# A change to a kernel

A Trainium2 kernel in raw Bass. Each change is traced through the code before it is run; then its result is given, and at the end why.

## The inputs

From the reference program:

~~~python
kernel_name = 'mk_vit_tower_d1_tok_img1024_r4_d5178e'
~~~

The reference program's inputs, by name, type and shape:

~~~text
x: float32 [4, 512, 256, 4]
L0_tok_weight: float32 [256, 4]
L0_tok_weighted_sum: float32 [256, 256]
L0_attn_qkv_w: float32 [768, 256]
L0_attn_qkv_b: float32 [768]
L0_attn_rpb: float32 [16, 25]
L0_attn_proj_w: float32 [256, 256]
L0_attn_proj_b: float32 [256]
L0_ffn_controller: float32 [256, 32, 4]
L0_ffn_f1: float32 [256, 32, 4, 32]
L0_ffn_bias: float32 [32, 4, 32]
L0_ffn_f2: float32 [32, 4, 32, 256]
~~~

## The kernel

This version passes the check below. Parts that the changes do not touch are left out, as marked.

~~~python
from contextlib import ExitStack
import numpy as np
import concourse.bass as bass
from concourse import mybir
F32 = mybir.dt.float32
F32R = mybir.dt.float32r
ALU = mybir.AluOpType
ACT = mybir.ActivationFunctionType
AX = mybir.AxisListType
P = 128
BATCH, SEQ, C, TAPS = 4, 512, 256, 4
TILES = SEQ // P
NT = BATCH * TILES
KIN = C * TAPS
HEADS, HD, WIN = 16, 16, 13
RPB = 2 * WIN - 1
BLK = 16
KEYS = 32
NBLK = SEQ // BLK
MASKED = -1.0e38
EPS = 1e-5
GROUP = 32
NG = BATCH * SEQ // GROUP
EXPERTS, FF = 128, 32
ROUND = 8
X0 = (2, 2)
PREP = (5, 4)
HIGH0 = (4, 3)
SBUF_FROM, SBUF_TO = 2 * 1024, 229344
def key_base(blk):
    return min(max(BLK * blk - 8, 0), SEQ - KEYS)
def neighbourhood(blk, q):
    query = BLK * blk + q
    first = min(max(query - WIN // 2, 0), SEQ - WIN)
    return first - key_base(blk), first - query + WIN - 1
def build(nc, x, w_taps, w_sum, qkv_w, qkv_b, rpb, proj_w, proj_b, controller, f1, f_bias, f2, ties, out):
# ... lines 37 to 40 left out
    v_scratch = nc.dram_tensor("v_scratch", [SEQ, C], F32, kind="Internal").ap()
    tab_scratch = nc.dram_tensor("tab_scratch", [3, 2, BLK, 8, KEYS], F32, kind="Internal").ap()
    with ExitStack() as ctx:
        ctx.enter_context(nc.allow_non_contiguous_dma(reason="small weights and windows"))
        def sem(name):
            return ctx.enter_context(nc.semaphore(name))
        bank = [ctx.enter_context(nc.psum_tensor(f"bank{i}", [P, 512], F32)) for i in range(8)]
        at = [SBUF_FROM]
        def place(name, *shape, dt=F32):
            tensor = nc.alloc_sbuf_tensor_at(name, [P, *shape], dt, offset=at[0])
            at[0] += (4 * int(np.prod(shape)) + 31) // 32 * 32
            assert at[0] <= SBUF_TO, (name, at[0])
            return tensor
# ... lines 54 to 150 left out
        def high_in(b):
            return 5 + 6 * b
        def after(base, n):
            return base[0] + n, base[1] + n
        def jobs_in(b):
            return 5 + 8 * b, 4 + 9 * b, 4 + 8 * b, 2 + 3 * b
        END01, END2, END3, ENDW = 32, 36, 32, 12
        XN_TURNED = 31 + 2
        def perm_job(t):
            return PREP[t % 2] + 31 + t // 2 + (1 if t >= 4 else 0)
        MIX0 = [PREP[0] + END01 + 8, PREP[1] + END01 + 8, END2, END3] + [ENDW + 8 + 2, ENDW + 8 + 2, ENDW + 8, ENDW + 8]
        COMB0 = [n + 4 for n in MIX0]
        @block.sync
        def _(sp):
            def load_x(b, waits):
                for t in range(TILES):
                    if waits is not None:
                        sp.wait_ge(copied[1], waits + t + 1)
                    sp.dma_start(x_sb[:, t, :], x_d[4 * b + t, :, :] if isinstance(b, int) else
                                 x_d[bass.ds(4 * b + t, 1), :, :].rearrange("a p n -> (a p) n")).then_inc(x_loaded[t], 16)
            def spread_kv(b, jw, j2, j3, first):
                for i in (6, 7):
                    sp.wait_ge(copied[i], jw + 1)
                for g in range(4):
                    sp.dma_start(k_bd[32 * g:32 * g + 32, :, g, :], kT[32 * g:32 * g + 32, :, :]).then_inc(k_spread, 16)
                sp.wait_ge(copied[2], j2)
                sp.wait_ge(copied[3], j3)
                if not first:
                    sp.wait_ge(v_spread, 128 * b)
                sp.dma_start(v_scratch.rearrange("(t p) c -> p t c", p=P), v_sb[:, :, :]).then_inc(v_written, 16)
                sp.wait_ge(v_written, 16 * (b + 1))
                for g in range(4):
                    rows = slice(32 * g, 32 * g + 32)
                    inner = bass.AP(v_scratch.tensor, (BLK - 8) * C + 64 * g, [[C, KEYS], [BLK * C, NBLK - 2], [1, 64]])
                    edges = bass.AP(v_scratch.tensor, 64 * g, [[C, KEYS], [(SEQ - KEYS) * C, 2], [1, 64]])
                    v4 = v_bd[rows, :, g, :, :].rearrange("p n a c -> p n (a c)")
                    sp.dma_start(v4[:, 1:NBLK - 1, :], inner).then_inc(v_spread, 16)
                    sp.dma_start(v4[:, 0:NBLK:NBLK - 1, :], edges).then_inc(v_spread, 16)
            sp.dma_start(w_sum_sb[:, :, :], w_sum.rearrange("(o p) i -> p o i", p=P)).then_inc(tok_w_loaded, 16)
            sp.dma_start(w_taps_sb[:, :, :], w_taps.rearrange("(o p) d -> p o d", p=P)).then_inc(tok_w_loaded, 16)
            load_x(0, None)
            sp.dma_start(qkv_sb[:, :, :], qkv_w.rearrange("(r p) c -> p r c", p=P)).then_inc(qkv_w_loaded, 16)
            for r in range(2):
                for a in range(2):
                    sp.dma_start(proj_sb[:, r, a * P:(a + 1) * P].rearrange("p (n d) -> p n d", d=HD),
                                 proj_w[r * P:(r + 1) * P, :].rearrange("p (n a d) -> p a n d", a=2, d=HD)[:, a, :, :]).then_inc(qkv_w_loaded, 16)
            sp.dma_start(f_bias_sb[0:32, :].rearrange("g (j f) -> g j f", j=4),
                         f_bias.rearrange("e s f -> (e s f)").rearrange("(j g f) -> g j f", j=4, g=32)).then_inc(qkv_w_loaded, 16)
            sp.wait_ge(tab_masked, 1)
            sp.dma_start(tab_scratch.rearrange("v a q n r -> (v a q) (n r)"), tab_fill[0:96, :]).then_inc(tab_loaded, 16)
            sp.dma_start(ctl_sb[:, :, :], controller.rearrange("(k p) e s -> p k (e s)", p=P)).then_inc(ctl_loaded, 16)
            sp.dma_start(qkv_bc[:, :], qkv_b.rearrange("(r p) -> p r", p=P)[:, 0:4]).then_inc(vec_loaded, 16)
            for a in range(2):
                sp.dma_start(v_bias[:, :].rearrange("p (g a c) -> p a g c", g=4, a=2)[:, a, :, :],
                             bass.AP(qkv_b.tensor, 2 * C + 128 * a, [[0, P], [32, 4], [1, 32]])).then_inc(vec_loaded, 16)
            sp.dma_start(p_bias[:, :], bass.AP(proj_b.tensor, 0, [[0, P], [1, C]])).then_inc(vec_loaded, 16)
            sp.dma_start(tie[:, :], bass.AP(ties.tensor, 0, [[0, P], [1, GROUP]])).then_inc(vec_loaded, 16)
            sp.wait_ge(tab_loaded, 16)
            runs = 0
            for v, blk in enumerate((0, 1, NBLK - 1)):
                q = 0
                while q < BLK:
                    (r0, s0), n = neighbourhood(blk, q), 1
                    while q + n < BLK and neighbourhood(blk, q + n) == (r0 + n, s0):
                        n += 1
                    row = (v * 2 * BLK + q) * 256 + r0
                    if n == 1:
                        pairs = [(bass.AP(tab_scratch.tensor, row, [[BLK * 256, 2], [KEYS, 8], [1, WIN]]),
                                  bass.AP(rpb.tensor, s0, [[RPB, 2], [2 * RPB, 8], [1, WIN]]))]
                    else:
                        pairs = [(bass.AP(tab_scratch.tensor, row + par * BLK * 256, [[256 + 1, n], [KEYS, 8], [1, WIN]]),
                                  bass.AP(rpb.tensor, par * RPB + s0, [[0, n], [2 * RPB, 8], [1, WIN]])) for par in range(2)]
                    for dst, src in pairs:
                        sp.dma_start(dst, src).then_inc(tab_loaded, 16)
                        runs += 1
                    q += n
            sp.wait_ge(tab_loaded, 16 * (1 + runs))
            for quad in range(4):
                sp.dma_start(bias_tab[:, quad, :], bass.AP(tab_scratch.tensor, 32 * 256, [[0, 4], [256, 32], [1, 256]])).then_inc(tab_spread, 16)
            sp.wait_ge(tab_spread, 64)
            sp.dma_start(bias_tab[0:32, 0, :], bass.AP(tab_scratch.tensor, 0, [[256, 32], [1, 256]])).then_inc(tab_spread, 16)
            sp.dma_start(bias_tab[96:128, 3, :], bass.AP(tab_scratch.tensor, 2 * 32 * 256, [[256, 32], [1, 256]])).then_inc(tab_spread, 16)
            load_x(1, X0[1])
            sp.wait_ge(bd_zeroed, 2)
            spread_kv(0, 0, 4, 4, True)
            with sp.Fori(0, 2) as b:
                j01, j2, j3, jw = jobs_in(b)
                load_x(b + 2, PREP[1] + j01)
                spread_kv(b + 1, jw + 1, j2 + 8, j3 + 8, False)
            j01, j2, j3, jw = jobs_in(2)
            sp.wait_ge(filled[2], j2 + 2)
            sp.wait_ge(filled[3], j3 + 2)
            def load_f1(f1_sb, rounds):
                for rnd in rounds:
                    for k in range(2):
                        sp.dma_start(f1_sb[:, rnd % 2, k, :, :], f1_d.rearrange("p k (j g n) -> p k j g n", j=4, g=4)
                                     [:, k, :, rnd, :]).then_inc(f1_loaded[rnd], 16)
            load_f1(f1_early, (0, 1))
            spread_kv(3, jw + 1, j2 + 8, j3 + 8, False)
            sp.wait_ge(filled[7], ENDW)
            for j in range(4):
                sp.dma_start(f2_sb[32 * j:32 * j + 32, :, :],
                             f2_d.rearrange("(j g f) d -> j f g d", j=4, g=32)[j]).then_inc(f2_loaded, 16)
            sp.wait_ge(perm_done, BATCH)
            sp.wait_ge(h2_kept, BATCH - 1)
            load_f1(f1_late, (2, 3))
            for t in range(NT):
                sp.wait_ge(copied[2 + t % 2], COMB0[2 + t % 2] + t // 2 + 1)
                sp.dma_start(out_d[t], y_sb[:, t % 4, :]).then_inc(y_stored[t % 4], 16)
            for s in range(4):
                sp.wait_ge(y_stored[s], 16 * (NT // 4))
        @block.tensor
        def _(pe):
            def room(i, job):
                if not (isinstance(job, int) and job == 0):
                    pe.wait_ge(copied[i], job)
            def turn4(i, job, sources):
                room(i, job)
                n = 0
                for s in sources:
                    k, m = s.shape[0], int(np.prod(s.shape[1:]))
                    last = nc.tensor.transpose(bank[i][0:m, n:n + k], s, ident[0:k, 0:k])
                    n += k
                last.then_inc(filled[i], 1)
            def products(out, terms):
                passes = [(lh, rh) for lh, ll, rh, rl in terms] + [(lh, rl) for lh, ll, rh, rl in terms] + \
                         [(ll, rh) for lh, ll, rh, rl in terms]
                for n, (lhs, rhs) in enumerate(passes):
                    last = nc.tensor.matmul(out, lhs, rhs, start=(n == 0), stop=(n == len(passes) - 1))
                return last
            def turn_token_weights():
                pe.wait_ge(ident_ready, 1)
                for n in range(4):
                    pe.wait_ge(w_mixed, 2 * (n + 1))
                    turn4(n % 2, n // 2, [w_mix[:, :, :, :].rearrange("p o i d -> p o (i d)")[:, o, k * P:(k + 1) * P]
                                          for k in (2 * n, 2 * n + 1) for o in range(2)])
            def turn_qkv_weights(n):
                pe.wait_ge(qkv_w_loaded, 96)
                turn4(n % 2, X0[n % 2] + TILES + n // 2, [qkv_sb[:, r, k * P:(k + 1) * P] for r in (2 * n, 2 * n + 1) for k in range(2)])
            def turn_x(b, t, base):
                pe.wait_ge(x_loaded[t], 16 * (b + 1))
                for i in range(2):
                    turn4(i, base[i] + t, [x_sb[:, t, (4 * i + k) * P:(4 * i + k + 1) * P] for k in range(4)])
            def token_products(t, base, j2, j3):
                i, j = (2, j2) if t % 2 == 0 else (3, j3)
                pe.wait_ge(copied[0], base[0] + t + 1)
                pe.wait_ge(copied[1], base[1] + t + 1)
                room(i, j + t // 2)
                s = t % 2
                products(bank[i][:, 0:C], [(xT_high[:, s, k, :], xT_low[:, s, k, :], w_tok_high[:, k, :], w_tok_low[:, k, :])
                                           for k in range(8)]).then_inc(filled[i], 1)
            def turn_xn(b, j01, ready, rows=xn, first=0):
                pe.wait_ge(ready, 4 * (b + 1))
                for i in range(2):
                    turn4(i, PREP[i] + j01, [rows[:, first + t, i * P:(i + 1) * P] for t in range(TILES)])
            def wide(r, j01, jw):
                if r == 2:
                    for i in range(2):
                        pe.wait_ge(copied[i], PREP[i] + j01 + 1)
                room(4 + r, jw)
                products(bank[4 + r][:, :], [(w_qkv_high[:, k, r * P:(r + 1) * P], w_qkv_low[:, k, r * P:(r + 1) * P],
                                              xnT_high[:, k, :], xnT_low[:, k, :]) for k in range(2)]).then_inc(filled[4 + r], 1)
            def value_rows(t, j2, j3):
                i, j = (2, j2) if t % 2 == 0 else (3, j3)
                room(i, j + t // 2)
                products(bank[i][:, 0:C], [(xnT_high[:, k, t * P:(t + 1) * P], xnT_low[:, k, t * P:(t + 1) * P],
                                            w_qkv_high[:, k, 2 * C:3 * C], w_qkv_low[:, k, 2 * C:3 * C])
                                           for k in range(2)]).then_inc(filled[i], 1)
            def scores(b, jw, tiles):
# ... lines 320 to 323 left out
                for t in tiles:
# ... lines 325 to 332 left out
                    last.then_inc(filled[4 + t], 1)
            def turn_probs(b, t, j01):
                pe.wait_ge(exp_done, 4 * b + t + 1)
                turn4(t % 2, PREP[t % 2] + j01 + t // 2, [score[:, t, n, :] for n in range(4)])
            def values(b, t, j01, jw):
                pe.wait_ge(copied[t % 2], PREP[t % 2] + j01 + t // 2 + 1)
                if t == 0:
                    pe.wait_ge(v_spread, 128 * (b + 1))
                room(4 + t, jw)
                for n in range(4):
                    for c in range(4):
                        blk, half = 8 * t + 4 * (n // 2) + c, n % 2
                        last = nc.tensor.matmul(bank[4 + t][32 * c:32 * c + 32, n * P:(n + 1) * P],
                                                probT[:, t % 2, n, 32 * c:32 * c + 32], v_bd[:, blk, :, half, :],
                                                start=True, stop=True, tile_position=(0, 32 * c))
                last.then_inc(filled[4 + t], 1)
            def turn_att(b, t, j2):
                pe.wait_ge(att_scaled, 4 * b + t + 1)
                turn4(2, j2 + t, [att[:, t, n, :] for n in range(2)])
            def out_proj(t, j2, j3):
                pe.wait_ge(copied[2], j2 + t + 1)
                room(3, j3 + t)
                for a in range(2):
                    last = nc.tensor.matmul(bank[3][:, 0:C], attT[:, t % 2, a, :], w_proj[:, a, :], start=(a == 0), stop=(a == 1))
                last.then_inc(filled[3], 1)
            def route(b, j01, j2):
                for i in range(2):
                    pe.wait_ge(copied[i], PREP[i] + j01 + 1)
                room(2, j2)
                products(bank[2][:, :], [(ctl_high[:, k, :], ctl_low[:, k, :], xnT_high[:, k, :], xnT_low[:, k, :])
                                         for k in range(2)]).then_inc(filled[2], 1)
            turn_token_weights()
            turn_x(0, 0, X0)
            turn_x(0, 1, X0)
            token_products(0, X0, 0, 0)
            turn_x(0, 2, X0)
            token_products(1, X0, 0, 0)
            turn_x(0, 3, X0)
            token_products(2, X0, 0, 0)
            turn_qkv_weights(0)
            turn_qkv_weights(1)
            token_products(3, X0, 0, 0)
            turn_qkv_weights(2)
            turn4(1, PREP[1] + 3, [proj_sb[:, o, a * P:(a + 1) * P] for a in range(2) for o in range(2)])
            turn4(0, PREP[0] + 3, [f_bias_sb[0:32, :]])
            turn_xn(0, 4, xn_ready)
            for r in (2, 3, 0, 1):
                wide(r, 4, 0)
            for t in range(TILES):
                value_rows(t, 2, 2)
            scores(0, 1, range(TILES))
            with pe.Fori(0, 3) as b:
                j01, j2, j3, jw = jobs_in(b)
                ja, j2a, j3a = j01 + 4, j2 + 2, j3 + 2
                x_jobs = after(PREP, j01)
                turn_x(b + 1, 0, x_jobs)
                turn_x(b + 1, 1, x_jobs)
                token_products(0, x_jobs, j2, j3)
                turn_x(b + 1, 2, x_jobs)
                token_products(1, x_jobs, j2, j3)
                turn_x(b + 1, 3, x_jobs)
                token_products(2, x_jobs, j2, j3)
                turn_probs(b, 0, ja)
                turn_probs(b, 1, ja)
                token_products(3, x_jobs, j2, j3)
                values(b, 0, ja, jw)
                turn_probs(b, 2, ja)
                values(b, 1, ja, jw)
                turn_att(b, 0, j2a)
                turn_probs(b, 3, ja)
                values(b, 2, ja, jw)
                turn_att(b, 1, j2a)
                out_proj(0, j2a, j3a)
                values(b, 3, ja, jw)
                turn_xn(b + 1, ja + 2, xn_ready)
                turn_att(b, 2, j2a)
                out_proj(1, j2a, j3a)
                wide(2, ja + 2, jw + 1)
                turn_att(b, 3, j2a)
                out_proj(2, j2a, j3a)
                wide(3, ja + 2, jw + 1)
                out_proj(3, j2a, j3a)
                wide(0, ja + 2, jw + 1)
                wide(1, ja + 2, jw + 1)
                for t in range(TILES):
                    value_rows(t, j2 + 6, j3 + 6)
                scores(b + 1, jw + 2, (0,))
                turn_xn(b, ja + 3, xn2_ready)
                scores(b + 1, jw + 2, (1, 2))
                route(b, ja + 3, j2 + 8)
                scores(b + 1, jw + 2, (3,))
            turn_probs(3, 0, 29)
            turn_probs(3, 1, 29)
            values(3, 0, 29, 11)
            turn_probs(3, 2, 29)
            values(3, 1, 29, 11)
            turn_att(3, 0, 31)
            turn_probs(3, 3, 29)
            values(3, 2, 29, 11)
            turn_att(3, 1, 31)
            out_proj(0, 31, 28)
            values(3, 3, 29, 11)
            turn_att(3, 2, 31)
            out_proj(1, 31, 28)
            def turn_perm(t):
                if t % TILES == 0:
                    pe.wait_ge(perm_done, t // TILES + 1)
                turn4(t % 2, perm_job(t), [permT[:, t * P:(t + 1) * P]])
            def dispatch(t):
                pe.wait_ge(copied[t % 2], perm_job(t) + 1)
                pe.wait_ge(cur_ready, t + 1)
                for half in range(2):
                    k = 4 + 2 * (t % 2) + half
                    room(k, ENDW + t // 2)
                    cols = slice(half * P, (half + 1) * P)
                    nc.tensor.matmul(bank[k][:, :], x_cur_high[:, t % 4, cols], perm_bd[:, t % 2, :, :], start=True, stop=False)
                    nc.tensor.matmul(bank[k][:, :], x_cur_low[:, t % 4, cols], perm_bd[:, t % 2, :, :],
                                     start=False, stop=True).then_inc(filled[k], 1)
            turn_perm(0)
            turn_att(3, 3, 31)
            out_proj(2, 31, 28)
            turn_perm(1)
            out_proj(3, 31, 28)
            dispatch(0)
            turn_perm(2)
            dispatch(1)
            turn_perm(3)
# ... lines 460 to 493 left out
            def turn_mixed(t):
                for a in range(2):
                    i = 4 * (t % 2) + a
                    turn4(i, COMB0[i] + t // 2, [interT[:, half, 4 * t + c, :] for c in (2 * a, 2 * a + 1) for half in range(2)])
# ... lines 498 to 510 left out
        def weights_qkv(src, parts, n, put):
            view = src.rearrange("p (r k o) -> p r k o", r=2, k=2)
            for r in range(2):
                if n < 2:
                    pick = [w[:, :, (2 * n + r) * P:(2 * n + r + 1) * P] for w in parts]
                    last = put(pick, view[:, r, :, :])
                else:
                    pick = [w[:, :, 2 * C:3 * C].rearrange("p k (g a c) -> p a k g c", g=4, a=2)[:, r, :, :, :] for w in parts]
                    last = put(pick, view[:, r, :, :].rearrange("p k (g c) -> p k g c", g=4))
            return last
# ... lines 521 to 535 left out
        def take_mixed(eng, copy, u, i):
            s = 4 * (u % 2) + i
            eng.wait_ge(filled[s], MIX0[s] + u // 2 + 1)
            dst = interT[:, :, :, 4 * u + i:EXPERTS:32].rearrange("p a g j -> p a j g")
            src = bank[s].rearrange("p (a j g) -> p a j g", a=2, j=4)
            copy(dst, src).then_inc(copied[s], 1)
        def batch_of(tensor, b):
            return tensor[:, bass.ds(4 * b, 4), :]
        def tile_of(tensor, n):
            return tensor[:, bass.ds(n, 1), :].rearrange("p a c -> p (a c)")
        def flat(ap):
            return ap.rearrange("p a b -> p (a b)")
        @block.scalar
        def _(act):
            def take(i, job, dst, src):
                act.wait_ge(filled[i], job + 1)
                nc.scalar.copy(dst, src).then_inc(copied[i], 1)
            def high(i, job, dst):
                act.wait_ge(filled[i], job + 1)
                nc.scalar.copy(dst, bank[i][:, :]).then_inc(high_done[i], 1)
            def take_x(t, base, j2, j3):
                if t >= 2:
                    act.wait_ge(filled[2 + t % 2], (j2, j3)[t % 2] + 1)
                for i in range(2):
                    high(i, base[i] + t, flat(xT_high[:, t % 2, 4 * i:4 * i + 4, :]))
            def exps(b, t):
                act.wait_ge(shifted, 4 * b + t + 1)
                nc.scalar.activation(score[:, t, :, :], score[:, t, :, :], ACT.Exp).then_inc(exp_done, 1)
            def take_xn(j01):
                for i in range(2):
                    high(i, PREP[i] + j01, xnT_high[:, i, :])
            def queries(half, jw):
                act.wait_ge(filled[4 + half], jw + 1)
                for a in range(2):
                    last = nc.scalar.activation(q_eo[:, half, :, a, :], bank[4 + half].rearrange("p (n q) -> p n q", q=BLK), ACT.Identity,
                                                bias=q_bias[:, half, a:a + 1], scale=q_scale[:, a:a + 1])
                last.then_inc(copied[4 + half], 1)
            def probs(t, j01, jw):
                if t >= 2:
                    act.wait_ge(filled[4 + t - 2], jw + 1)
                take(t % 2, PREP[t % 2] + j01 + t // 2, flat(probT[:, t % 2, :, :]), bank[t % 2][:, :])
            def evens(t, jw):
                act.wait_ge(filled[4 + t], jw + 1)
                if t >= 2:
                    act.wait_ge(copied[4 + t - 2], jw + 1)
                nc.scalar.mul(even[:, t % 2, :].rearrange("p (n d) -> p n d", d=HD),
                              bank[4 + t].rearrange("p (n a d) -> p n a d", a=2, d=HD)[:, :, 0, :],
                              parity[:, 0:1]).then_inc(even_done, 1)
            for n in range(4):
                high(n % 2, n // 2, flat(w_tok_high[:, 2 * n:2 * n + 2, :]))
            for t in range(TILES):
                take_x(t, X0, 0, 0)
            for n in range(3):
                act.wait_ge(filled[n % 2], X0[n % 2] + TILES + n // 2 + 1)
                weights_qkv(bank[n % 2], [w_qkv_high], n, lambda dst, src: nc.scalar.copy(dst[0], src)).then_inc(high_done[n % 2], 1)
            take(1, PREP[1] + 3, flat(w_proj[:, :, :]), bank[1][:, :])
            take(0, PREP[0] + 3, f_biasT[:, :], bank[0][:, 0:32])
            act.wait_ge(ctl_loaded, 16)
            nc.scalar.copy(ctl_high[:, :, :], ctl_sb[:, :, :]).then_inc(ctl_high_done, 1)
            take_xn(4)
            act.wait_ge(q_consts, 3)
            queries(0, 0)
            queries(1, 0)
            exps(0, 0)
            exps(0, 1)
            with act.Fori(0, 3) as b:
                j01, j2, j3, jw = jobs_in(b)
                ja = j01 + 4
                take_x(0, after(PREP, j01), j2, j3)
                take_x(1, after(PREP, j01), j2, j3)
                take_x(2, after(PREP, j01), j2, j3)
                exps(b, 2)
                take_x(3, after(PREP, j01), j2, j3)
                probs(0, ja, jw)
                exps(b, 3)
                probs(1, ja, jw)
                evens(0, jw)
                probs(2, ja, jw)
                evens(1, jw)
                probs(3, ja, jw)
                evens(2, jw)
                evens(3, jw)
                take_xn(ja + 2)
                queries(0, jw + 1)
                queries(1, jw + 1)
                take_xn(ja + 3)
                nc.scalar.copy(batch_of(xn2, b), xn[:, :, :]).then_inc(xn2_kept, 1)
                exps(b + 1, 0)
                nc.scalar.copy(batch_of(h, b), h2[:, :, :]).then_inc(h2_kept, 1)
                exps(b + 1, 1)
            probs(0, 29, 11)
            exps(3, 2)
            probs(1, 29, 11)
            exps(3, 3)
            evens(0, 11)
            probs(2, 29, 11)
            evens(1, 11)
            probs(3, 29, 11)
            evens(2, 11)
            evens(3, 11)
            def take_dispatched(s, job, groups):
                for half in range(2):
                    k = 4 + 2 * s + half
                    act.wait_ge(filled[k], ENDW + job + 1)
                    nc.scalar.copy(dispT[:, half, :, groups], bank[k].rearrange("p (c e) -> p e c", c=4)).then_inc(copied[k], 1)
            for t in range(3):
                take_dispatched(t % 2, t // 2, slice(4 * t, 4 * t + 4))
            take_xn(XN_TURNED)
            take_dispatched(1, 1, slice(12, 16))
            with act.Fori(2, NT // 2) as i2:
                for s in range(2):
                    take_dispatched(s, i2, bass.ds(8 * i2 + 4 * s, 4))
            for u in (0, 1):
                spread_inner(act, u, (0, 1), inner_spread_a)
            for u in range(ROUND):
                for i in (0, 2):
                    take_mixed(act, nc.scalar.copy, u, i)
                if u + 2 < ROUND:
                    spread_inner(act, u + 2, (0, 1), inner_spread_a)
            with act.Fori(0, NT // 2) as i2:
                for s in range(2):
                    act.wait_ge(filled[2 + s], COMB0[2 + s] + i2)
                    take(4 * s, COMB0[4 * s] + i2, flat(mixed[:, s, 0:2, :]), bank[4 * s][:, :])
        @block.vector
        def _(dve):
            def low(i, n, dst, high_part):
                dve.wait_ge(high_done[i], n + 1)
                nc.vector.tensor_tensor(dst, bank[i][:, :], high_part.bitcast(F32), ALU.subtract).then_inc(copied[i], 1)
            def take_x(t, base):
                for i in range(2):
                    ks = slice(4 * i, 4 * i + 4)
                    low(i, base[i] + t, flat(xT_low[:, t % 2, ks, :]), flat(xT_high[:, t % 2, ks, :]))
            def keep_h(b, t, j2, j3):
                i, j = (2, j2) if t % 2 == 0 else (3, j3)
                if t == 0 and not (isinstance(b, int) and b == 0):
                    dve.wait_ge(h_biased, 4 * b)
                dve.wait_ge(filled[i], j + t // 2 + 1)
                nc.vector.bn_stats(stat[:, t, :], bank[i][:, 0:C]).then_inc(stat_done, 1)
                nc.vector.tensor_copy(h1[:, t, :], bank[i][:, 0:C]).then_inc(copied[i], 1)
            def variance(b, stats, stats_done, m_v, aggregated, v_eps, added):
                dve.wait_ge(stats_done, 4 * (b + 1))
                nc.vector.memset(v_eps[:, :], EPS).then_inc(aggregated, 1)
                for t in range(TILES):
                    nc.vector.bn_aggr(m_v[:, t, :], stats[:, t, :]).then_inc(aggregated, 1)
                dve.wait_ge(aggregated, 5 * (b + 1))
                nc.vector.tensor_tensor(v_eps[:, :], m_v[:, :, 1], v_eps[:, :], ALU.add).then_inc(added, 1)
            def normalise(b, rows, m_v, inv, inv_ready, done, dst):
                dve.wait_ge(inv_ready, b + 1)
                for t in range(TILES):
                    nc.vector.tensor_scalar(dst[:, t, :], rows[:, t, :], m_v[:, t, 0:1], inv[:, t:t + 1],
                                            ALU.subtract, ALU.mult).then_inc(done, 1)
            def first_variance(b, j2, j3):
                dve.wait_ge(copied[2], j2 + 2)
                dve.wait_ge(copied[3], j3 + 2)
                variance(b, stat, stat_done, mean_var, aggr_done, var_eps, eps_added)
            def first_norm(b):
                normalise(b, h1, mean_var, rstd, rstd_ready, xn_ready, xn)
            def take_xn(n):
                for i in range(2):
                    low(i, HIGH0[i] + n, xnT_low[:, i, :], xnT_high[:, i, :])
            def keys(b, half, jw, first):
                if half == 0 and not first:
                    dve.wait_ge(k_spread, 64 * b)
                    dve.wait_ge(v_written, 16 * b)
                dve.wait_ge(filled[6 + half], jw + 1)
                nc.vector.tensor_scalar(kT[:, half, :], bank[6 + half][:, :], qkv_bc[:, 2 + half:3 + half], None,
                                        ALU.add).then_inc(copied[6 + half], 1)
            def value_rows(t, j2, j3):
                i, j = (2, j2) if t % 2 == 0 else (3, j3)
                dve.wait_ge(filled[i], j + t // 2 + 1)
                nc.vector.tensor_tensor(v_sb[:, t, :], bank[i][:, 0:C], v_bias[:, :], ALU.add).then_inc(copied[i], 1)
            def rows_of(t):
                return score[:, t, :, :].rearrange("p n (g r) -> p (n g) r", r=KEYS)
            def row_maxima(b, t, jw):
                dve.wait_ge(filled[4 + t], jw + 1)
                lo = 0 if t == 0 else 2 if t == 3 else 1
                nc.vector.tensor_tensor(flat(score[:, t, :, :]), bank[4 + t][:, :],
                                        flat(bias_tab[:, lo:lo + 2, :]), ALU.add).then_inc(copied[4 + t], 1)
                dve.wait_ge(copied[4 + t], jw + 1)
                nc.vector.tensor_reduce(row_max[:, t, :], rows_of(t), AX.X, ALU.max).then_inc(max_done, 1)
            def row_sums(b, t):
                dve.wait_ge(exp_done, 4 * b + t + 1)
                nc.vector.tensor_reduce(row_sum[:, t, :], rows_of(t), AX.X, ALU.add).then_inc(sum_done, 1)
                dve.wait_ge(sum_done, 4 * b + t + 1)
                nc.vector.reciprocal(row_inv[:, t, :], row_sum[:, t, :]).then_inc(inv_done, 1)
            def odds(b, t):
                dve.wait_ge(even_done, 4 * b + t + 1)
                nc.vector.scalar_tensor_tensor(
                    out=att[:, t, :, :].rearrange("p n (m d) -> p (n m) d", d=HD),
                    in0=bank[4 + t].rearrange("p (n a d) -> p n a d", a=2, d=HD)[:, :, 1, :], scalar=parity[:, 1:2],
                    in1=even[:, t % 2, :].rearrange("p (n d) -> p n d", d=HD), op0=ALU.mult, op1=ALU.add).then_inc(copied[4 + t], 1)
            def turned(t, j2, j3):
                if t >= 2:
                    dve.wait_ge(filled[3], j3 + t - 2 + 1)
                dve.wait_ge(filled[2], j2 + t + 1)
                nc.vector.tensor_copy(attT[:, t % 2, :, :].rearrange("p a (n q) -> p n a q", q=BLK),
                                      bank[2][:, 0:256].rearrange("p (n a q) -> p n a q", a=2, q=BLK)).then_inc(copied[2], 1)
            def residual(b, t, j3):
                row = h2[:, t, :] if b is not BATCH - 1 else h[:, 4 * b + t, :]
                dve.wait_ge(filled[3], j3 + t + 1)
                dve.wait_ge(h_biased, 4 * b + t + 1)
                nc.vector.tensor_tensor(row, bank[3][:, 0:C], tile_of(h, 4 * b + t), ALU.add).then_inc(copied[3], 1)
                dve.wait_ge(copied[3], j3 + t + 1)
                nc.vector.bn_stats(stat2[:, t, :], row).then_inc(stat2_done, 1)
            def second_norm(b):
                if b is not BATCH - 1:
                    normalise(b, h2, mean_var2, rstd2, rstd2_ready, xn2_ready, xn)
                else:
                    normalise(b, h[:, NT - TILES:NT, :], mean_var2, rstd2, rstd2_ready, xn2_ready, xn2[:, NT - TILES:NT, :])
            def route(b, j2):
                dve.wait_ge(filled[2], j2 + 1)
                by_group = logit[:, :].rearrange("p (g t) -> p g t", t=GROUP)
                groups = SEQ // GROUP
                nc.vector.tensor_tensor(by_group, bank[2].rearrange("p (g t) -> p g t", t=GROUP),
                                        tie[:, :].unsqueeze(1).broadcast_to([P, groups, GROUP]), ALU.add).then_inc(copied[2], 1)
                dve.wait_ge(copied[2], j2 + 1)
                nc.vector.tensor_reduce(gmax[:, :], by_group, AX.X, ALU.max).then_inc(gmax_done, 1)
                dve.wait_ge(gmax_done, b + 1)
                nc.vector.tensor_tensor(permT[:, bass.ds(SEQ * b, SEQ)].rearrange("p (g t) -> p g t", t=GROUP), by_group,
                                        gmax[:, :].unsqueeze(2).broadcast_to([P, groups, GROUP]), ALU.is_equal).then_inc(perm_done, 1)
            nc.vector.memset(tab_fill[:, :], MASKED).then_inc(tab_masked, 1)
            nc.vector.memset(minus_half[:, :], -0.5).then_inc(half_set, 1)
            dve.wait_ge(tok_w_loaded, 32)
            quart = C // 4
            for n in range(4):
                for o in range(2):
                    cols = slice(quart * n, quart * (n + 1))
                    nc.vector.tensor_tensor(w_mix[:, o, cols, :], w_sum_sb[:, o, cols].unsqueeze(2).broadcast_to([P, quart, TAPS]),
                                            w_taps_sb[:, o, :].unsqueeze(1).broadcast_to([P, quart, TAPS]), ALU.mult).then_inc(w_mixed, 1)
            dve.wait_ge(ident_ready, 1)
            nc.vector.tensor_reduce(parity[:, :], ident[:, :].rearrange("p (c a q) -> p a c q", c=4, a=2), AX.XY, ALU.add).then_inc(masks_ready, 1)
            nc.vector.tensor_reduce(quarter[:, :], ident[:, :].rearrange("p (c q) -> p c q", c=4), AX.X, ALU.add).then_inc(masks_ready, 1)
            for n in range(4):
                ks = slice(2 * n, 2 * n + 2)
                low(n % 2, n // 2, flat(w_tok_low[:, ks, :]), flat(w_tok_high[:, ks, :]))
            def qkv_weights(n):
                dve.wait_ge(high_done[n % 2], X0[n % 2] + TILES + n // 2 + 1)
                weights_qkv(bank[n % 2], [w_qkv_low, w_qkv_high], n, lambda dst, src: nc.vector.tensor_tensor(
                    dst[0], src, dst[1].bitcast(F32), ALU.subtract)).then_inc(copied[n % 2], 1)
            for t in range(TILES):
                take_x(t, X0)
                if t:
                    keep_h(0, t - 1, 0, 0)
            qkv_weights(0)
            qkv_weights(1)
            keep_h(0, 3, 0, 0)
            first_variance(0, 0, 0)
            qkv_weights(2)
            dve.wait_ge(ctl_high_done, 1)
            nc.vector.tensor_tensor(ctl_low[:, :, :], ctl_sb[:, :, :], ctl_high[:, :, :].bitcast(F32), ALU.subtract).then_inc(ctl_split, 1)
            dve.wait_ge(masks_ready, 2)
            dve.wait_ge(vec_loaded, 80)
            nc.vector.tensor_scalar(q_scale[:, :], parity[:, :], HD ** -0.5, None, ALU.mult).then_inc(q_consts, 1)
            dve.wait_ge(q_consts, 1)
            for half in range(2):
                nc.vector.tensor_scalar(q_bias[:, half, :], q_scale[:, :], qkv_bc[:, half:half + 1], None, ALU.mult).then_inc(q_consts, 1)
            first_norm(0)
            take_xn(4)
            for half in range(2):
                keys(0, half, 0, True)
            for t in range(TILES):
                value_rows(t, 2, 2)
            dve.wait_ge(tab_spread, 96)
            row_maxima(0, 0, 1)
            row_maxima(0, 1, 1)
            with dve.Fori(0, 3) as b:
                j01, j2, j3, jw = jobs_in(b)
                n, j2a, j3a = high_in(b), j2 + 2, j3 + 2
                take_x(0, after(HIGH0, n))
                take_x(1, after(HIGH0, n))
                keep_h(b + 1, 0, j2, j3)
                take_x(2, after(HIGH0, n))
                row_maxima(b, 2, jw - 1)
                keep_h(b + 1, 1, j2, j3)
                take_x(3, after(HIGH0, n))
                row_maxima(b, 3, jw - 1)
                row_sums(b, 0)
                keep_h(b + 1, 2, j2, j3)
                row_sums(b, 1)
                row_sums(b, 2)
                odds(b, 0)
                keep_h(b + 1, 3, j2, j3)
                first_variance(b + 1, j2, j3)
                row_sums(b, 3)
                odds(b, 1)
                turned(0, j2a, j3a)
                first_norm(b + 1)
                odds(b, 2)
                turned(1, j2a, j3a)
                residual(b, 0, j3a)
                odds(b, 3)
                take_xn(n + 4)
                turned(2, j2a, j3a)
                residual(b, 1, j3a)
                turned(3, j2a, j3a)
                keys(b + 1, 0, jw + 1, False)
                residual(b, 2, j3a)
                keys(b + 1, 1, jw + 1, False)
                residual(b, 3, j3a)
                variance(b, stat2, stat2_done, mean_var2, aggr2_done, var_eps2, eps2_added)
                value_rows(0, j2 + 6, j3 + 6)
                value_rows(1, j2 + 6, j3 + 6)
                second_norm(b)
                value_rows(2, j2 + 6, j3 + 6)
                value_rows(3, j2 + 6, j3 + 6)
                row_maxima(b + 1, 0, jw + 2)
                take_xn(n + 5)
                row_maxima(b + 1, 1, jw + 2)
                route(b, j2 + 8)
            for t in (2, 3):
                row_maxima(3, t, 10)
            for t in range(TILES):
                row_sums(3, t)
                if t == 2:
                    odds(3, 0)
            odds(3, 1)
            turned(0, 31, 28)
            odds(3, 2)
            turned(1, 31, 28)
            residual(3, 0, 28)
            odds(3, 3)
            turned(2, 31, 28)
            residual(3, 1, 28)
            turned(3, 31, 28)
            def dispatch_operands(t):
                dve.wait_ge(x_high_done, t + 1)
                nc.vector.tensor_tensor(x_cur_low[:, t % 4, :], xn2[:, t, :], x_cur_high[:, t % 4, :].bitcast(F32),
                                        ALU.subtract).then_inc(cur_ready, 1)
                dve.wait_ge(filled[t % 2], perm_job(t) + 1)
                if t >= 2:
                    dve.wait_ge(filled[5 + 2 * (t % 2)], ENDW + t // 2)
                nc.vector.tensor_tensor(perm_bd[:, t % 2, :, :], bank[t % 2][:, 0:P].unsqueeze(1).broadcast_to([P, 4, P]),
                                        quarter[:, :].unsqueeze(2).broadcast_to([P, 4, P]), ALU.mult).then_inc(copied[t % 2], 1)
            dispatch_operands(0)
            residual(3, 2, 28)
            dispatch_operands(1)
            residual(3, 3, 28)
            variance(3, stat2, stat2_done, mean_var2, aggr2_done, var_eps2, eps2_added)
            dispatch_operands(2)
            second_norm(3)
            dispatch_operands(3)
            take_xn(23)
            for t in range(4, 7):
                dispatch_operands(t)
            route(3, 35)
            for t in range(7, NT):
                dispatch_operands(t)
            for rnd in range(4):
                i, g0 = 4 + rnd % 2, 8 * rnd
                dve.wait_ge(filled[i], ENDW + 8 + rnd // 2 + 1)
                nc.vector.tensor_tensor(innerT[:, g0:g0 + ROUND, :], bank[i].rearrange("p (g n) -> p g n", g=ROUND),
                                        f_biasT[:, g0:g0 + ROUND].unsqueeze(2).broadcast_to([P, ROUND, NG]),
                                        ALU.add).then_inc(copied[i], 1)
                if rnd == 0:
                    for u in (0, 1):
                        spread_inner(dve, u, (2, 3), inner_spread_v)
            for u in range(ROUND):
                for i in (1, 3):
                    take_mixed(dve, nc.vector.tensor_copy, u, i)
                if u + 2 < ROUND:
                    spread_inner(dve, u + 2, (2, 3), inner_spread_v)
            def take_turned(s, job):
                k = s % 2
                dve.wait_ge(filled[2 + k], COMB0[2 + k] + job)
                dve.wait_ge(filled[4 * k + 1], COMB0[4 * k + 1] + job + 1)
                nc.vector.tensor_copy(flat(mixed[:, k, 2:4, :]), bank[4 * k + 1][:, :]).then_inc(copied[4 * k + 1], 1)
            def add_experts(s, tile, job, stored):
                k = s % 2
                dve.wait_ge(filled[2 + k], COMB0[2 + k] + job + 1)
                if stored is not None:
                    dve.wait_ge(y_stored[s], stored)
                nc.vector.tensor_tensor(y_sb[:, s, :], bank[2 + k][:, 0:C], tile_of(h, tile), ALU.add).then_inc(copied[2 + k], 1)
            take_turned(0, 0)
            for t in range(4):
                take_turned((t + 1) % 4, (t + 1) // 2)
                add_experts(t, t, t // 2, None)
            with dve.Fori(1, NT // 4 - 1) as i4:
                for s in range(4):
                    take_turned((s + 1) % 4, 2 * i4 + (s + 1) // 2)
                    add_experts(s, 4 * i4 + s, 2 * i4 + s // 2, 16 * i4)
            for t in range(NT - 4, NT):
                if t + 1 < NT:
                    take_turned((t + 1) % 4, (t + 1) // 2)
                add_experts(t % 4, t, t // 2, 16 * (t // 4))
        @block.gpsimd
        def _(pool):
            nc.gpsimd.memset(ident[:, :], 0.0).then_inc(ident_zero, 1)
            pool.wait_ge(ident_zero, 1)
            nc.gpsimd.affine_select(out=ident[:, :], in_=ident[:, :], compare_op=ALU.not_equal, fill=1.0, base=0,
                                    pattern=[[-1, P]], channel_multiplier=1).then_inc(ident_ready, 1)
            def power(b, sem_in, src, dst, sem_out):
                pool.wait_ge(sem_in, b + 1)
                nc.gpsimd.tensor_tensor(dst[:, :], src[:, :], minus_half[:, :], ALU.pow).then_inc(sem_out, 1)
            def add_bias(b):
                for t in range(TILES):
                    nc.gpsimd.tensor_tensor(tile_of(h, 4 * b + t), h1[:, t, :], p_bias[:, :], ALU.add).then_inc(h_biased, 1)
            def shift(b, t):
                pool.wait_ge(max_done, 4 * b + t + 1)
                rows = score[:, t, :, :].rearrange("p n (g r) -> p (n g) r", r=KEYS)
                nc.gpsimd.tensor_tensor(rows, rows, row_max[:, t, :].unsqueeze(2).broadcast_to([P, 16, KEYS]),
                                        ALU.subtract).then_inc(shifted, 1)
            def scale(b, t, jw):
                pool.wait_ge(copied[4 + t], jw + 1)
                pool.wait_ge(inv_done, 4 * b + t + 1)
                rows = att[:, t, :, :].rearrange("p n (m d) -> p (n m) d", d=HD)
                nc.gpsimd.tensor_tensor(rows, rows, row_inv[:, t, :].unsqueeze(2).broadcast_to([P, 16, HD]),
                                        ALU.mult).then_inc(att_scaled, 1)
            pool.wait_ge(half_set, 1)
            power(0, eps_added, var_eps, rstd, rstd_ready)
            pool.wait_ge(copied[0], PREP[0] + TILES)
            pool.wait_ge(copied[1], PREP[1] + TILES)
            nc.gpsimd.memset(v_bd[:, :, :, :, :], 0.0).then_inc(bd_zeroed, 1)
            pool.wait_ge(vec_loaded, 80)
            pool.wait_ge(ctl_split, 1)
            pool.wait_ge(tab_loaded, 16)
            nc.gpsimd.memset(k_bd[:, :, :, :], 0.0).then_inc(bd_zeroed, 1)
            add_bias(0)
            shift(0, 0)
            shift(0, 1)
            with pool.Fori(0, 3) as b:
                j01, j2, j3, jw = jobs_in(b)
                shift(b, 2)
                shift(b, 3)
                scale(b, 0, jw)
                power(b + 1, eps_added, var_eps, rstd, rstd_ready)
                for t in range(1, TILES):
                    scale(b, t, jw)
                add_bias(b + 1)
                power(b, eps2_added, var_eps2, rstd2, rstd2_ready)
                shift(b + 1, 0)
                shift(b + 1, 1)
            shift(3, 2)
            shift(3, 3)
            def high_part(t):
                if t >= 4:
                    pool.wait_ge(filled[5 + 2 * (t % 2)], ENDW + (t - 4) // 2 + 1)
                nc.gpsimd.tensor_copy(x_cur_high[:, t % 4, :], xn2[:, t, :]).then_inc(x_high_done, 1)
            pool.wait_ge(filled[7], ENDW - 1)
            pool.wait_ge(v_written, 16 * BATCH)
            pool.wait_ge(xn2_kept, BATCH - 1)
            high_part(0)
            high_part(1)
            for t in range(TILES):
                scale(3, t, 11)
            high_part(2)
            high_part(3)
            power(3, eps2_added, var_eps2, rstd2, rstd2_ready)
            for t in range(4, NT):
                if t == NT - TILES:
                    pool.wait_ge(xn2_ready, 4 * BATCH)
                high_part(t)
            pool.wait_ge(perm_done, BATCH)
            nc.gpsimd.memset(inner_bd[:, :, :, :, :], 0.0).then_inc(inner_zeroed, 1)
_IN = ["x", "L0_tok_weight", "L0_tok_weighted_sum", "L0_attn_qkv_w", "L0_attn_qkv_b", "L0_attn_rpb", "L0_attn_proj_w",
       "L0_attn_proj_b", "L0_ffn_controller", "L0_ffn_f1", "L0_ffn_bias", "L0_ffn_f2"]
def kernel(**inputs):
    import concourse.bacc as bacc
    from concourse.bass_utils import run_bass_kernel_spmd
    nc = bacc.Bacc("TRN2", target_bir_lowering=False, num_devices=1, dynamic_dma_scratch_size=1024)
    arrays, args = {}, []
    arrays["ties"] = np.float32(1e-6) / np.float32(GROUP - 1) * np.arange(GROUP, dtype=np.float32)
    for name in _IN:
        arrays[name] = np.ascontiguousarray(inputs[name])
        args.append(nc.dram_tensor(name, arrays[name].shape, mybir.dt.from_np(arrays[name].dtype), kind="ExternalInput").ap())
    args.append(nc.dram_tensor("ties", (GROUP,), F32, kind="ExternalInput").ap())
    args.append(nc.dram_tensor("out", (BATCH, SEQ, C), F32, kind="ExternalOutput").ap())
    build(nc, *args)
    r = run_bass_kernel_spmd(nc, [arrays], core_ids=[0])
    return r.results[0]["out"]
~~~

## The check

Each version is built for the chip and then run in the instruction-level simulator with its race detector on. The run must end, and the outputs must be finite and agree with the reference within bounds. A version can fail by a data race, a semaphore race, a deadlock, NaN or inf, wrong values, a read of memory that it has not written, or a refusal by the build. The simulator fills memory that was never written with NaN and refuses most reads of bytes that still belong to an earlier tile.

## Change 1, to the kernel above

~~~diff
--- before.py
+++ after.py
@@ -235,7 +235,7 @@
             spread_kv(0, 0, 4, 4, True)
             with sp.Fori(0, 2) as b:
                 j01, j2, j3, jw = jobs_in(b)
-                load_x(b + 2, PREP[1] + j01)
+                load_x(b + 2, PREP[1] + j01 + 1)
                 spread_kv(b + 1, jw + 1, j2 + 8, j3 + 8, False)
             j01, j2, j3, jw = jobs_in(2)
             sp.wait_ge(filled[2], j2 + 2)
@@ -384,32 +384,32 @@
             with pe.Fori(0, 3) as b:
                 j01, j2, j3, jw = jobs_in(b)
                 ja, j2a, j3a = j01 + 4, j2 + 2, j3 + 2
-                x_jobs = after(PREP, j01)
+                x_jobs = after(PREP, j01 + 1)
+                turn_probs(b, 0, j01)
+                turn_probs(b, 1, j01)
                 turn_x(b + 1, 0, x_jobs)
+                values(b, 0, j01, jw)
                 turn_x(b + 1, 1, x_jobs)
+                values(b, 1, j01, jw)
                 token_products(0, x_jobs, j2, j3)
                 turn_x(b + 1, 2, x_jobs)
                 token_products(1, x_jobs, j2, j3)
                 turn_x(b + 1, 3, x_jobs)
                 token_products(2, x_jobs, j2, j3)
-                turn_probs(b, 0, ja)
-                turn_probs(b, 1, ja)
+                turn_probs(b, 2, ja)
+                turn_probs(b, 3, ja)
                 token_products(3, x_jobs, j2, j3)
-                values(b, 0, ja, jw)
-                turn_probs(b, 2, ja)
-                values(b, 1, ja, jw)
                 turn_att(b, 0, j2a)
-                turn_probs(b, 3, ja)
                 values(b, 2, ja, jw)
+                out_proj(0, j2a, j3a)
                 turn_att(b, 1, j2a)
-                out_proj(0, j2a, j3a)
                 values(b, 3, ja, jw)
+                out_proj(1, j2a, j3a)
                 turn_xn(b + 1, ja + 2, xn_ready)
                 turn_att(b, 2, j2a)
-                out_proj(1, j2a, j3a)
+                out_proj(2, j2a, j3a)
                 wide(2, ja + 2, jw + 1)
                 turn_att(b, 3, j2a)
-                out_proj(2, j2a, j3a)
                 wide(3, ja + 2, jw + 1)
                 out_proj(3, j2a, j3a)
                 wide(0, ja + 2, jw + 1)
@@ -601,17 +601,18 @@
             with act.Fori(0, 3) as b:
                 j01, j2, j3, jw = jobs_in(b)
                 ja = j01 + 4
-                take_x(0, after(PREP, j01), j2, j3)
-                take_x(1, after(PREP, j01), j2, j3)
-                take_x(2, after(PREP, j01), j2, j3)
+                x_jobs = after(PREP, j01 + 1)
+                probs(0, j01, jw)
+                probs(1, j01, jw)
+                take_x(0, x_jobs, j2, j3)
+                evens(0, jw)
+                take_x(1, x_jobs, j2, j3)
+                evens(1, jw)
                 exps(b, 2)
-                take_x(3, after(PREP, j01), j2, j3)
-                probs(0, ja, jw)
                 exps(b, 3)
-                probs(1, ja, jw)
-                evens(0, jw)
+                take_x(2, x_jobs, j2, j3)
+                take_x(3, x_jobs, j2, j3)
                 probs(2, ja, jw)
-                evens(1, jw)
                 probs(3, ja, jw)
                 evens(2, jw)
                 evens(3, jw)
@@ -801,35 +802,36 @@
             with dve.Fori(0, 3) as b:
                 j01, j2, j3, jw = jobs_in(b)
                 n, j2a, j3a = high_in(b), j2 + 2, j3 + 2
-                take_x(0, after(HIGH0, n))
-                take_x(1, after(HIGH0, n))
+                x_high_jobs = after(HIGH0, n)
+                row_sums(b, 0)
+                row_sums(b, 1)
+                take_x(0, x_high_jobs)
+                odds(b, 0)
+                take_x(1, x_high_jobs)
+                odds(b, 1)
+                row_maxima(b, 2, jw - 1)
+                row_maxima(b, 3, jw - 1)
                 keep_h(b + 1, 0, j2, j3)
-                take_x(2, after(HIGH0, n))
-                row_maxima(b, 2, jw - 1)
+                take_x(2, x_high_jobs)
                 keep_h(b + 1, 1, j2, j3)
-                take_x(3, after(HIGH0, n))
-                row_maxima(b, 3, jw - 1)
-                row_sums(b, 0)
+                take_x(3, x_high_jobs)
+                row_sums(b, 2)
+                row_sums(b, 3)
                 keep_h(b + 1, 2, j2, j3)
-                row_sums(b, 1)
-                row_sums(b, 2)
-                odds(b, 0)
                 keep_h(b + 1, 3, j2, j3)
                 first_variance(b + 1, j2, j3)
-                row_sums(b, 3)
-                odds(b, 1)
                 turned(0, j2a, j3a)
+                odds(b, 2)
                 first_norm(b + 1)
-                odds(b, 2)
                 turned(1, j2a, j3a)
                 residual(b, 0, j3a)
                 odds(b, 3)
+                residual(b, 1, j3a)
                 take_xn(n + 4)
                 turned(2, j2a, j3a)
-                residual(b, 1, j3a)
                 turned(3, j2a, j3a)
+                residual(b, 2, j3a)
                 keys(b + 1, 0, jw + 1, False)
-                residual(b, 2, j3a)
                 keys(b + 1, 1, jw + 1, False)
                 residual(b, 3, j3a)
                 variance(b, stat2, stat2_done, mean_var2, aggr2_done, var_eps2, eps2_added)
@@ -842,14 +844,15 @@
                 take_xn(n + 5)
                 row_maxima(b + 1, 1, jw + 2)
                 route(b, j2 + 8)
+            row_sums(3, 0)
+            row_sums(3, 1)
             for t in (2, 3):
                 row_maxima(3, t, 10)
-            for t in range(TILES):
-                row_sums(3, t)
-                if t == 2:
-                    odds(3, 0)
+            odds(3, 0)
             odds(3, 1)
             turned(0, 31, 28)
+            row_sums(3, 2)
+            row_sums(3, 3)
             odds(3, 2)
             turned(1, 31, 28)
             residual(3, 0, 28)
@@ -954,11 +957,12 @@
             shift(0, 1)
             with pool.Fori(0, 3) as b:
                 j01, j2, j3, jw = jobs_in(b)
+                scale(b, 0, jw)
+                scale(b, 1, jw)
                 shift(b, 2)
                 shift(b, 3)
-                scale(b, 0, jw)
                 power(b + 1, eps_added, var_eps, rstd, rstd_ready)
-                for t in range(1, TILES):
+                for t in (2, 3):
                     scale(b, t, jw)
                 add_bias(b + 1)
                 power(b, eps2_added, var_eps2, rstd2, rstd2_ready)
~~~

### Trace

1. The hunks in diff order.
- SP: `load_x(b + 2, PREP[1] + j01 + 1)` moves the threshold on `copied[1]` that guards `x_sb`.
- PE: `turn_probs` 0 and 1 move to the front with base `j01`, x jobs become `j01 + 1`, `values` 0 and 1 go between the x turns, and `out_proj`/`turn_att` are reordered (banks 0-7, `filled`, `copied`).
- ACT: `probs`, `evens`, `exps` and `take_x` are reordered to match (`probT`, `even`, `xT_high`).
- DVE loop: `row_sums` and `odds` 0 and 1 go early, with `residual` and `turned` shifted (`row_sum`, `row_inv`, `att`, `attT`, banks 2 and 3).
- DVE tail: `row_sums(3, 0)` and `(3, 1)` go first, 2 and 3 after `turned(0, 31, 28)`.
- Pool: `scale` 0 and 1 go before `shift` 2 and 3.
No tensor is added.

2. Do the bank 0/1 job numbers still tile? For b=0, j01=5, offset by PREP=(5,4). Bank 0 before the loop: weight turns 2, x 4, qkv n=0 and 2, f_bias, xn, so 10 jobs, and 10 = PREP[0]+5. In the loop: probs 0 at j01, x at j01+1..j01+4, probs 2 at `ja + t // 2` = j01+5, xn at `ja + 2` = j01+6, xn2 at j01+7. That makes eight, with no gap, for `5 + 8 * b`. Bank 1 holds probs 1, x, probs 3, xn and xn2 in the same numbers, starting at 9. At b=1 j01=13, at b=2 21; the exit value is 29, which the tail uses for `turn_probs(3, 0, 29)`. ACT uses the same: `probs(0, j01, jw)`, `x_jobs = after(PREP, j01 + 1)`, `probs(2, ja, jw)`. The counts agree.

3. Does DVE's separate count change? `high_done` counts only high copies, and probs go through `take`, which increments `copied`. The order of highs is still x0..x3, xn, xn2, so `HIGH0 + n + t` with n=5+6b holds.

4. Can SP overwrite `x_sb[:, t]` too early? It waits for `copied[1]` at PREP[1]+j01+t+2. The x tile t of batch b+1 is bank 1 job PREP[1]+j01+1+t, whose completion gives exactly that count. `turn_x` fills bank 0 first, and the Trainium skill's TensorE page says matmuls complete in program order, so both turns have read the tile. Closed by `sp.wait_ge(copied[1], waits + t + 1)`.

5. Are the new first instructions ready at b=0? `turn_probs(0, 0, 5)` needs exp_done 1 and copied[0]=10; `exps(0, 0)` and `exps(0, 1)` precede ACT's loop, and `take_xn(4)` on DVE gives the tenth copy. `values(b, 0)` needs v_spread 128: `spread_kv(0, ...)` runs before SP's loop. At b=1 it needs 256 from `spread_kv(1)`, after `load_x(2)` in SP trip 0, which waits only on x of batch 1. At b=2 it needs 384, from SP trip 1. `room(4, jw)` at jw=2 needs wide and scores taken, the second by `row_maxima(0, 0, 1)`. `room(5, jw)` is met likewise.

6. Deadlock in the first half, b=0. ACT: probs 0, probs 1, take_x 0. PE `turn_x(1, 0)` needs copied[0]>=11, copied[1]>=10, from those probs. DVE's `row_sums(0, 0)` and `(0, 1)` need exp_done 1 and 2, already scheduled. `values(0, 0)` lets `evens(0)` and then `odds(0, 0)` run. `turn_x(1, 1)` needs DVE's take_x 0, which precedes that odds. `values(0, 1)` gives `evens(1)`, `odds(0, 1)`. Pool's `scale` 0 and 1 need copied[4]=3, copied[5]=3 and inv_done 1 and 2: all available. Then `row_maxima` 2 and 3 on DVE precede any need for shift 2, so `exps(0, 2)` and `exps(0, 3)` finish before ACT's take_x 2. That waits for filled[2]>=j2+1 from `token_products(0)`, which PE issues after x0 and x1 were taken. No cycle.

7. Second half. PE needs x2's copies for `turn_x(1, 3)`: DVE's take_x 2 follows `keep_h(b + 1, 0)`, which needs only token product 0 and h_biased 4(b+1), from the preceding add_bias. `row_sums` 2 and 3 need exp_done 4b+4, already passed. `keep_h` 2 and 3 need products 2 and 3; product 3 is preceded by `turn_probs` 2 and 3, with room once x3 is copied. `turn_att(0)` needs copied[2]>=j2+2 from `keep_h` 2. `odds(b, 2)` after `turned(0)` needs `values(b, 2)`, issued right after `turn_att(0)`. `power(b + 1)` comes after the shifts and before `scale(b, 2)`, and its eps_added precedes `turned(0)` on DVE.

8. The moved residuals. PE `out_proj(1)` waits for turned 1 and `room(3, j3a + 1)`, residual 0. DVE runs turned 1, residual 0, odds 3, residual 1. Residual 0 needs `out_proj(0)`; odds 3 needs `values(b, 3)`, ahead of `out_proj(1)`. Then `out_proj(2)` needs turned 2 and residual 1: take_xn on DVE precedes turned 2 and needs ACT's xn high, after `evens(3)`; `turn_xn` and `turn_att(2)` are issued before `out_proj(2)`. `wide(2)` and `turn_att(3)` follow; turned 3 needs the latter and out_proj 1. `out_proj(3)` needs turned 3 and residual 2, whose `out_proj(2)` is earlier. No cycle here.

9. Slot reuse. `probT` slot 0 at probs 0 was last read by `values(b-1, 2)`; ACT waited for filled[6] in `evens(2, jw)`. Slot 1 closes by `evens(3, jw)`. For t=2, `act.wait_ge(filled[4 + t - 2], jw + 1)` guards `values(b, 0)`. `even` slot 0 for t=2 is held by `act.wait_ge(copied[4 + t - 2], jw + 1)`. `attT` slot 1 at turned 3 waits for out_proj 1. `xT` slot reuse at t=2 and 3 waits for products 0 and 1.

10. Is `row_inv[:, 0, :]` rewritten while Pool still reads batch b-1? DVE passed `turned(3)` of b-1, which follows `turn_att(3)`, which waits for `att_scaled` 4(b-1)+4. So all four scales are complete. The same chain protects `att` for early `odds(b, 0)`.

11. Are `xn`, `v_bd` and `h1` safe? `first_norm` comes after exp_done of (b,1), which follows ACT's copy of `xn` in that in-order queue. SP's next `v_bd` writes follow keys, after `wide(2)`, which PE still issues after `values(b, 3)`. `add_bias(b + 1)` follows power, which follows all `keep_h` copies through eps_added.

12. PSUM. Each reordered fill keeps its `room`; `evens` and `odds` on one bank stay ordered by `even_done`; `high` and `low` by `high_done`. `row_maxima` 2 and 3 precede `room(6, jw)` and `room(7, jw)` releases.

13. The tail. DVE: sums 0 and 1, maxima 2 and 3, odds 0 and 1, turned 0. ACT's exps (3,2) and (3,3) get their shifts, then `evens(0)`, probs 2, `evens(1)`. turned 0 needs only `scale(3, 0)`: inv_done 13, copied[4]=12, both met. `row_sums` 2 and 3 follow, and scale 2 waits for inv_done 15. All counts rise in order of t.

14. Left out: `scores`, `spread_inner` and the placement lines; an alias of `even` or `att` with the x buffers cannot be seen.

15. Forecast: every moved wait has a producer ahead of it and every job number lines up. The riskiest new access is the early `turn_probs` with x turns on the same banks, closed by `room(i, job)` and the j01+1 base. A pass is expected, with residual risk in unseen placement.

Verdict before the run: it passes the check (chance of passing: 88 in 100).

### Result

The version passed the check.

## Why change 1 passed

A near version failed with a data race:

~~~text
RaceCondition: Single-core race (core 0)
WRITE(x_sb_56) without proper synchronization with prior op READ(x_sb_56) which is PE instruction #290, but this WRITE is only synchronized with PE instructions through #289. The current op is SDMA packets on HWDGE queue of SP (qSPDynamicHW) engines 0,1,2,3,4,5,6,7,8,9,10,11,12,13,14,15 (#60 on engine 0).
Prior Instruction I-728 :  PE Matmult wait:S[copied0]>=R[PE_tmp_725] out=[dt.float32@bank0_set:[[512, 128], [1, 128]]] in=[dt.float32@ident_49_set:[[128, 128], [1, 128]], dt.float32@x_sb_56_set:[[4096, 128], [1, 128]]] start_tensor_calc=True stop_tensor_calc=True is_transpose=True tile_size=(128, 128) tile_position=(0, 0) 
[cut]
~~~

From that version to this one:

~~~diff
--- before.py
+++ after.py
@@ -236,5 +236,5 @@
             with sp.Fori(0, 2) as b:
                 j01, j2, j3, jw = jobs_in(b)
-                load_x(b + 2, PREP[1] + j01)
+                load_x(b + 2, PREP[1] + j01 + 1)
                 spread_kv(b + 1, jw + 1, j2 + 8, j3 + 8, False)
             j01, j2, j3, jw = jobs_in(2)
~~~

The place most easily broken is `x_sb`. With probs 0 and 1 turned first, the x turns become bank 1 jobs `PREP[1] + j01 + 1 + t`, but SP's refill of `x_sb` counts `copied[1]` on its own. SP waits for `waits + t + 1`. With `load_x(b + 2, PREP[1] + j01 + 1)`, b=0, t=0, that is 11, which only the copy of x tile 0 (job 10) can give. `turn_x` fills bank 0 before bank 1, so both turns have read the tile by then.

The near version differs only in lacking that `+ 1`. Its wait of 10 is met by the copy of probs 1 (job 9), before tile 0 is turned. The message fits: the DMA on the SP queue writes `x_sb` ordered only through PE #289, while #290, a transpose into bank 0 that waits on `copied0`, reads it. This is likely tile 0, whose turn directly follows `turn_probs(b, 1, j01)`. The rule comes from the code's counts and the message: a DMA that overwrites a tile which PE reads must be ordered after the last read, here by a wait on a count that implies it.

The other moves hold because `room`, ACT's `take_x` and the `take` in `probs` name the new job numbers; the waits in `evens` count by `jw`, which the change leaves as it was.

On a chip. No chip run of this version is shown, and a pass in the simulator leaves that open.

The trace in hindsight. The forecast was right. Step 4 decided it: its count for `copied[1]` is the one the near version misses by one, and the run settles that. The job count of step 2 supports it.

Step 6 is false where it says PE issues `token_products(0)` "after x0 and x1 were taken": of the x copies it waits only for `base[0] + 0 + 1` and `base[1] + 0 + 1`, the copies of x0; x1 has been turned, not necessarily taken.

Step 13 is false in "turned 0 needs only `scale(3, 0)`": PE queues `turn_probs(3, 2, 29)` and `values(3, 1, 29, 11)` ahead of `turn_att(3, 0, 31)`, so exps (3,2) and probs 1 must come too; they do, without a cycle.

Step 14 left `scores` and placement open; the pass settles them for the simulator.

To carry over. When a reordering shifts a bank's job numbers, recompute every count on other engines that guards reuse of those jobs' source buffers, the DMA queue's refill wait included.
